# A change to a kernel

A Trainium2 kernel in raw Bass. Each change is traced through the code before it is run; then its result is given, and at the end why.

## The inputs

From the reference program:

~~~python
kernel_name = 'mk_decoder_preln_d1_seqx_r8_63ef2a'
~~~

The reference program's inputs, by name, type and shape:

~~~text
x: float32 [16, 256, 128]
ctx_1024: float32 [16, 64, 128]
mask_1x1xSxS2_ik0: int32 [1, 1, 256, 64]
L0_attn_ln_g: float32 [128]
L0_attn_ln_b: float32 [128]
L0_attn_W_in: float32 [512, 128]
L0_attn_W_x: float32 [96, 256]
L0_attn_W_dt: float32 [256, 64]
L0_attn_b_dt: float32 [256]
L0_attn_W_out: float32 [128, 256]
L0_attn_conv_w: float32 [256, 1, 4]
L0_attn_conv_b: float32 [256]
L0_attn_A_log: float32 [256, 16]
L0_attn_D_param: float32 [256]
L0_attn_alpha: float32 [1]
L0_xattn_w_q: float32 [128, 128]
L0_xattn_b_q: float32 [128]
L0_xattn_w_k: float32 [128, 128]
L0_xattn_b_k: float32 [128]
L0_xattn_w_v: float32 [128, 128]
L0_xattn_b_v: float32 [128]
L0_xattn_w_o: float32 [128, 128]
L0_xattn_b_o: float32 [128]
L0_ffn_W1: float32 [8, 128, 512]
L0_ffn_b1: float32 [8, 512]
L0_ffn_W2: float32 [8, 512, 128]
L0_ffn_b2: float32 [8, 128]
L0_ffn_Wg: float32 [128, 8]
L0_ffn_bg: float32 [8]
~~~

## The kernel

This version passes the check below. Parts that the changes do not touch are left out, as marked.

~~~python
import concourse.bass as bass
from concourse import mybir
from contextlib import ExitStack
ALU = mybir.AluOpType
ACT = mybir.ActivationFunctionType
BF16 = mybir.dt.bfloat16
F32 = mybir.dt.float32
I32 = mybir.dt.int32
U32 = mybir.dt.uint32
AX = mybir.AxisListType
P = 128
BATCH, SEQ, D = 16, 256, 128
DI, NST, DTR, TAPS = 256, 16, 64, 4
KEYS, HEADS, HD = 64, 16, 8
EXPERTS, HID = 8, 512
NB = 2
TOK = NB * SEQ
NTT = TOK // P
ROUNDS = BATCH // NB
DT = DI // P
NC = 4
CHUNKS = NB * NST // NC
STEPS = CHUNKS * DT
RING = 4
LAG = 2
BCR = 4
# ... lines 27 to 29 left out
HC = HID // P
EPS = 1e-5
ROWS = BATCH * SEQ
GT = 2
GROUP = GT * P
SPARE = EXPERTS * GROUP
SPLIT = 6
# ... lines 37 to 44 stand in the diff
MASKED = -1e30
class Part:
    def __init__(self, first, last, base, group):
        self.first, self.last, self.base, self.group = first, last, base, group
        self.region = (last - first) * TOK
        self.most = self.region // GROUP
        self.groups = 2 * self.region // GROUP + EXPERTS - 1
PARTS = [Part(0, SPLIT, 0, 0)]
PARTS.append(Part(SPLIT, ROUNDS, EXPERTS * PARTS[0].region + SPARE, PARTS[0].groups))
GROUPS = PARTS[0].groups + PARTS[1].groups
BEFORE = 3
# ... lines 56 to 58 left out
class Marks:
    def __init__(self, sem, names):
        self.sem, self.names = sem, names.split()
    def at(self, name, r):
        return r * len(self.names) + self.names.index(name) + 1
    def all(self, r):
        return (r + 1) * len(self.names)
def decoder(nc, x, ctx_in, mask, ln_g, ln_b, W_in, W_x, W_dt, b_dt, W_out, conv_w, conv_b, A_log, D_param,
            alpha, w_q, b_q, w_k, b_k, w_v, b_v, w_o, b_o, W1, b1, W2, b2, Wg, bg,
            c_ident, c_center, c_mean, c_pick, c_pickmax, c_blk, c_iota, out):
    with ExitStack() as es:
        def sb(name, shape, dt=F32):
            return es.enter_context(nc.sbuf_tensor(name, shape, dt))
        def ps(name, shape, dt=F32):
            return es.enter_context(nc.psum_tensor(name, shape, dt))
        def sem(name):
            return es.enter_context(nc.semaphore(name))
        ident = sb("ident", [P, P])
# ... lines 77 to 100 left out
        b1T = sb("b1T", [P, EXPERTS * HC])
# ... lines 102 to 134 left out
        xh = sb("xh", [P, 2, DT, TOK])
# ... lines 136 to 138 left out
        soft = sb("soft", [P, DT, TOK])
        dtm = sb("dtm", [P, 2, DT, TOK])
        xres = sb("xres", [P, 2, TOK])
        dA = sb("dA", [P, RING, NC, SEQ])
        prod = sb("prod", [P, RING, NC, SEQ])
# ... lines 144 to 187 left out
        hot = sb("hot", [P, 2, 2 * NTT + 1, EXPERTS], BF16)
# ... lines 189 to 195 left out
        over = xT[:, 0:EXPERTS * PARTS[0].most].rearrange("p (e g) -> p e g", e=EXPERTS)
        past = xn[:, 0:PARTS[0].groups * EXPERTS].rearrange("p (g e) -> p g e", e=EXPERTS)
        pasts = xn2[:, 0:PARTS[0].groups * EXPERTS].rearrange("p (g e) -> p g e", e=EXPERTS)
        expert = sb("expert", [P, GROUPS])
        start = sb("start", [P, PARTS[0].groups])
# ... lines 201 to 221 stand in the diff
        U = Rp[:, 0:2, :, :].rearrange("p a n s -> p (a n) s")
        DTX = Rp[:, 2, :, :]
        mscratch = Rp[:, 0, :, :].rearrange("p n s -> p (n s)")[:, 0:NB * QT * HEADS].rearrange("p (t h) -> p t h", h=HEADS)
        Y = ps("Y", [P, DT, SEQ])
        Mb = ps("Mb", [P, DT, 512])
        M = [Mb[:, d, :] for d in range(DT)]
        T = [ps("T0", [P, 512]), ps("T1", [P, 512])]
# ... lines 229 to 235 stand in the diff
        Gates = [M[1][:, 0:NTT * (EXPERTS + 1)], Yf[:, 0:NTT * (EXPERTS + 1)]]
        Counts = [M[0][:, 0:(NTT + 1) * EXPERTS], Yf[:, 0:(NTT + 1) * EXPERTS]]
# ... lines 238 to 247 left out
        Ap = Marks(sem("Ap"), "tr cen var cv0 cv1 rs0 rs1 wx dt")
        Aa = Marks(sem("Aa"), "xT sq ln rs ln2 rs2 h0 xh0 xh1 sr0 sr1 xd az ea L")
# ... lines 250 to 255 left out
        s_xres = sem("s_xres")
        s_bcs = sem("s_bcs")
        s_bc = [sem(f"s_bc{i}") for i in range(BCR)]
        s_dx = sem("s_dx")
        s_ex = sem("s_ex")
        s_u = sem("s_u")
        s_sc = sem("s_sc")
        s_pd = sem("s_pd")
        s_fd = sem("s_fd")
        s_ns = sem("s_ns")
        s_gy = sem("s_gy")
        s_wo = sem("s_wo")
        s_x1 = sem("s_x1")
        Tp = Marks(sem("Tp"), "kv cen var q " + " ".join(f"s{i}a s{i}b" for i in range(NB * QT)) + " m st00 st01 st10 st11 o wo")
        Ta = Marks(sem("Ta"), "KT V sq ln rs q m e00 e01 e10 e11 ld rd x2")
        Tv = Marks(sem("Tv"), "xq " + " ".join(f"mx{i}a mx{i}b" for i in range(NB * QT)) + " ma mb mc me n")
# ... lines 272 to 277 left out
        Fp = Marks(sem("Fp"), "g pf")
        Fa = Marks(sem("Fa"), "ln rs e")
        Fv = Marks(sem("Fv"), "nm lg mn " + " ".join(f"{w}{t}" for w in "ti" for t in range(NTT)) + " pk hot pos bs ch sf")
# ... lines 281 to 285 left out
        s_kp = sem("s_kp")
        s_kv = sem("s_kv")
# ... lines 288 to 298 stand in the diff
        s_xg = sem("s_xg")
        s_ua = sem("s_ua")
        s_ub = sem("s_ub")
        s_ra = sem("s_ra")
        s_rb = sem("s_rb")
        s_dn = sem("s_dn")
        s_ys = sem("s_ys")
        s_acc = [sem(f"s_acc{i}") for i in range(FINAL)]
        s_y = [sem(f"s_y{i}") for i in range(YR)]
        s_wt = sem("s_wt")
        s_e = [sem(f"s_e{i}") for i in range(FINAL)]
# ... lines 310 to 353 left out
        def rounds(body):
            for r in range(ROUNDS):
                for k in range(STEPS):
                    body(r, k)
        def lasts(slot, first, last):
            for n in range(first, min(last, LASTS)):
                slot(ROUNDS + n // STEPS, n % STEPS)
        def slots_of(j):
            return BEFORE + 2 * j, BEFORE + 2 * j + 1
        def group_of(r, k):
            return ((r - ROUNDS) * STEPS + k - BEFORE) // 2
        def ahead(r):
            return r + 2 < ROUNDS, r + 1 < ROUNDS
# ... lines 367 to 372 stand in the diff
            return k // (STEPS // NB), (k // DT) % (NST // NC), k % DT
        @block.sync
        def _(sp):
            for dst, src in first_loads:
                sp.dma_start(dst, src, allow_slow_non_contiguous=True).then_inc(s_first, 16)
            def load_x(r):
                if r:
                    sp.wait_ge(Ap.sem, Ap.at("tr", r - 1))
# ... lines 381 to 384 left out
            def store_x2(r):
                sp.wait_ge(Ta.sem, Ta.all(r))
                sp.dma_start(x2d[r, :, :, :], x2).then_inc(s_x2, 16)
            def store_first_bc():
                sp.wait_ge(Ha.sem, Ha.at("xd", 0))
                sp.dma_start(bcd[0, 0, :, :, :].rearrange("o n s -> (o n) s"), xdb[DTR + 1:DTR + 1 + 2 * NST, 0:SEQ]).then_inc(s_bcs, 16)
                sp.wait_ge(s_bcs, 16)
            def store_bc(r):
                sp.wait_ge(Aa.sem, Aa.at("xd", r))
                b = 0 if r else 1
                sp.dma_start(bcd[r % 2, b:, :, :, :].rearrange("b o n s -> (o n) b s"),
                             xdb[DTR + 1:DTR + 1 + 2 * NST, late_half(r)].rearrange("p (b s) -> p b s", b=NB - b)).then_inc(s_bcs, 16)
# ... lines 397 to 404 left out
            def blank_rows(r):
# ... lines 406 to 410 left out
                for h in range(2):
                    sp.dma_start(rows.rearrange("e (p h k) c -> h p e (k c)", h=2, k=2)[h],
                                 blank[:, :, :].rearrange("p k c -> p (k c)").unsqueeze(1).to_broadcast([P, EXPERTS, 2 * ROW])).then_inc(s_bl[r], 16)
            def blank_spare(r):
                n = SPARE // (2 * P)
                at = PARTS[part_of(r)].base + EXPERTS * PARTS[part_of(r)].region
                sp.dma_start(xsd[at:at + SPARE, :].rearrange("(n p k) c -> p n (k c)", n=n, k=2),
                             blank[:, :, :].rearrange("p k c -> p (k c)").unsqueeze(1).to_broadcast([P, n, 2 * ROW])).then_inc(s_bl[r], 16)
# ... lines 419 to 429 left out
            for r in range(ROUNDS):
# ... lines 431 to 435 left out
                    store_x2(r - 2)
                load_bc(r, 6)
# ... lines 438 to 444 stand in the diff
                    load_bc(r + 1, 1)
                    if r + 3 < ROUNDS:
                        load_x(r + 3)
                    load_bc(r + 1, 2)
                    load_bc(r + 1, 3)
# ... lines 450 to 471 stand in the diff
                sp.dma_start(ys[c][:, i * n:(i + 1) * n, :], src).then_inc(s_e[i], 16)
            def load_residual(i):
                n = ROUNDS // FINAL
                if i == 0:
                    sp.wait_ge(Tp.sem, Tp.at("o", ROUNDS - 1))
                sp.wait_ge(s_x2, 16 * n * (i + 1))
                sp.dma_start(acc[:, i * n * NTT:(i + 1) * n * NTT, :].rearrange("p (r t) c -> p r (t c)", t=NTT),
                             x2d[i * n:(i + 1) * n, :, :, :].rearrange("r p t c -> p r (t c)")).then_inc(s_acc[i], 16)
            def store_out(i):
                n = ROUNDS * NTT // FINAL
                sp.wait_ge(s_fin, 2 * n * (i + 1))
                sp.dma_start(od[i * n * P:(i + 1) * n * P, :].rearrange("(t p) d -> p t d", p=P), acc[:, i * n:(i + 1) * n, :]).then_inc(s_out, 16)
# ... lines 484 to 508 stand in the diff
                    load_results(*divmod(n, 2))
            for i in range(early):
                store_out(i)
            scattered(GROUPS)
            for i in range(early, FINAL):
# ... lines 514 to 517 left out
            sp.wait_ge(s_out, 16 * FINAL)
        @block.tensor
        def _(pe):
            def mm(o, l, r_, start=True, stop=True, **kw):
                return pe.matmul(o, l, r_, start=start, stop=stop, **kw)
            def turn_x(r):
                pe.wait_ge(s_x, 16 * (r + 1))
                if r:
                    pe.wait_ge(Av.sem, Av.all(r - 1))
                for t in range(NTT):
                    m = pe.transpose(M[1][:, t * P:(t + 1) * P], xin[:, t, :], ident[:, :])
                m.then_inc(Ap.sem, 1)
            def center_x(r):
                pe.wait_ge(Aa.sem, Aa.at("xT", r))
                if r >= 4:
                    pe.wait_ge(Fv.sem, Fv.at("pos", r - 4))
# ... lines 534 to 686 left out
                pe.wait_ge(Fv.sem, Fv.at("hot", r))
# ... lines 688 to 702 left out
            def slot(r, k):
                ln, nxt = ahead(r)
                prev, tail = behind(r)
# ... lines 706 to 737 left out
                        steps_in(r + 1)
                if prev and k == 5:
# ... lines 740 to 746 stand in the diff
                if prev:
                    if k == 8:
# ... lines 749 to 765 left out
            def drain(r, k):
                prev, tail = behind(r)
# ... lines 768 to 837 left out
            def body(r, k):
                sums(r, k)
                slot(r, k)
            def last(r, k):
                if k < LAG:
                    sums(r, k)
                drain(r, k)
            rounds(body)
            lasts(last, 0, BEFORE)
            free = {}
            for r in range(SPLIT, ROUNDS):
                free[group_of(r + 2, 4) + 3] = Fv.at("lg", r)
# ... lines 850 to 871 stand in the diff
                pe.wait_ge(s_rb, 2 * (j + 1))
                if j:
# ... lines 874 to 888 stand in the diff
                    tile_in(j + 2)
                lasts(drain, a, b)
                if j + 1 < GROUPS:
                    tile_up(j + 1)
                lasts(drain, b, b + 1)
                tile_down(j)
        @block.scalar
        def _(act):
            A = act.activation
            act.preload_act_table_set(EXP_LN)
            def square_x(r):
                act.wait_ge(Ap.sem, Ap.at("cen", r))
                A(sq[:, :], M[0], ACT.Square).then_inc(Aa.sem, 1)
            def inverse_roots_x(r):
                act.wait_ge(Ap.sem, Ap.at("var", r))
                A(rstd[:, :], M[1], ACT.Ln, bias=epsc[:, 0:1]).then_inc(Aa.sem, 1)
                act.wait_ge(Aa.sem, Aa.at("ln", r))
                A(rstd[:, :], rstd[:, :], ACT.Exp, scale=-0.5).then_inc(Aa.sem, 1)
                A(sq[:, :], M[1], ACT.Ln, bias=epsc[:, 1:2], scale=1.0 + EPS).then_inc(Aa.sem, 1)
                act.wait_ge(Aa.sem, Aa.at("ln2", r))
                A(sq[:, :], sq[:, :], ACT.Exp, scale=-0.5).then_inc(Aa.sem, 1)
            def att_square(r):
                act.wait_ge(Tp.sem, Tp.at("cen", r))
                A(sqt[:, :], T[0][:, :], ACT.Square, bias=ncbo[:, 0:1]).then_inc(Ta.sem, 1)
# ... lines 913 to 962 left out
            def first_half():
                half = slice(0, SEQ)
# ... lines 965 to 1067 left out
            def slot(r, k):
                ln, nxt = ahead(r)
                prev, tail = behind(r)
# ... lines 1071 to 1117 left out
            def drain(r, k):
                prev, tail = behind(r)
# ... lines 1120 to 1156 left out
            def copy_weights(first, last):
                for i in range(first, last):
# ... lines 1159 to 1161 left out
                    if i == SCALED:
                        A(dst, v, ACT.Copy, scale=alph[:, 0:1]).then_inc(s_tc, 1)
                    elif isinstance(dst, int):
                        A(wxT[:, dst, 0:DTR], v[:, 0, 0:DTR], ACT.Copy)
                        A(wxT[:, dst, DTR + 1:], v[:, 0, DTR:], ACT.Copy).then_inc(s_tc, 1)
                    else:
                        A(dst, v, ACT.Copy).then_inc(s_tc, 1)
# ... lines 1169 to 1175 left out
            def body(r, k):
                g = r * STEPS + k + 3
                if g < ROUNDS * STEPS:
                    decays(*divmod(g, STEPS))
                slot(r, k)
            rounds(body)
            lasts(drain, 0, BEFORE)
            def tile_in(j):
# ... lines 1184 to 1196 stand in the diff
                a, b = slots_of(j)
                tile_relu(j)
                if j + 2 < GROUPS:
                    tile_in(j + 2)
                lasts(drain, a, b + 1)
                if j == PARTS[1].group:
# ... lines 1203 to 1205 left out
        def _(pool):
            TT = pool.tensor_tensor
            def residual(r):
# ... lines 1209 to 1211 left out
                TT(xres[:, r % 2, :], xT[:, :], xn[:, :], ALU.add).then_inc(s_xres, 1)
            def times_c(r, k):
                g = r * STEPS + k
                pool.wait_ge(s_sc, g + 1)
                if g >= RING:
                    pool.wait_ge(s_ns, g - RING + 1)
                TT(prod[:, k % RING, :, :], hst[:, k % RING, :, :], BC[:, (k // 2) % BCR, 1, :, :], ALU.mult).then_inc(s_pd, 1)
            def fold(r, k):
                pool.wait_ge(s_pd, r * STEPS + k + 1)
# ... lines 1221 to 1230 left out
            def row_ids(r):
                if r:
                    pool.wait_ge(s_xs, 16 * 2 * NTT * r)
                pool.tensor_copy(x2o[:, :, ID], ids[:, r, :]).then_inc(Fg.sem, 1)
            def picks(r):
                pool.wait_ge(Fv.sem, Fv.at(f"i{NTT - 1}", r))
                TT(gaps[:, r * NTT:(r + 1) * NTT], top[:, :, 1], top[:, :, 0], ALU.subtract).then_inc(Fg.sem, 1)
                pool.tensor_copy(x2o[:, :, E0], topi[:, :, 0]).then_inc(Fg.sem, 1)
            def row_slots(r):
                pool.wait_ge(Fv.sem, Fv.at("sf", r))
                if r:
                    pool.wait_ge(s_xs, 16 * 2 * NTT * r)
                pool.tensor_copy(slots[:, :, :], slotf[:, :, :]).then_inc(Fg.sem, 1)
            def scatter(r, n):
                t, c = divmod(n, 2)
                if n == 0:
                    pool.wait_ge(s_bl[r], 32 + 16 * (r in (0, SPLIT)))
                    pool.wait_ge(Fg.sem, Fg.at("sl", r))
                    pool.wait_ge(Fa.sem, Fa.at("rs", r))
                    pool.wait_ge(Ta.sem, Ta.at("x2", r))
                pool.indirect_dma_start(out=xsd[:, :], out_offset=bass.IndirectOffsetOnAxis(ap=slots[:, c, t:t + 1], axis=0),
                                        in_=x2o[:, t, :], in_offset=None).then_inc(s_xs, 16)
            def slot(r, k):
                ln, nxt = ahead(r)
                prev, tail = behind(r)
# ... lines 1256 to 1266 stand in the diff
                        scatter(r - 2, 2)
# ... lines 1268 to 1273 stand in the diff
                    if k == 6:
                        scaled_logits(r - 2)
# ... lines 1276 to 1288 left out
            pool.iota(counti[:, :], [[1, PARTS[0].groups + 1]], base=0, channel_multiplier=0).then_inc(s_id0, 1)
# ... lines 1290 to 1296 left out
            for d in range(DT):
                pool.tensor_scalar(diagD[:, d, :], ident[:, :], dpar[:, d:d + 1], None, ALU.mult).then_inc(s_dg, 1)
            residual(0)
            folds = ((), (0,), (1, 2), (), (3, 4), (5,), (), (6, 7), (8,), (), (9,), (10,), (11, 12), (13,), (14,), (15,))
            def body(r, k):
                tail = behind(r)[1]
                times_c(r, k)
# ... lines 1304 to 1312 stand in the diff
                slot(r, k)
            rounds(body)
            lasts(drain, 0, BEFORE)
# ... lines 1316 to 1322 stand in the diff
            for j in range(GROUPS):
                a, b = slots_of(j)
                if j:
                    tile_back(j - 1)
                lasts(drain, a, b + 1)
            tile_back(GROUPS - 1)
        @block.vector
        def _(v):
# ... lines 1331 to 1349 left out
            def normed(r):
                v.wait_ge(Aa.sem, Aa.at("rs", r))
                v.tensor_tensor(xn[:, :], M[0], rstd[:, :], ALU.mult).then_inc(Av.sem, 1)
            def normed_input(r):
                v.wait_ge(Aa.sem, Aa.at("rs2", r))
                v.scalar_tensor_tensor(xn2[:, :], M[0], lng[:, 0:1], sq[:, :], ALU.mult, ALU.mult).then_inc(Av.sem, 1)
            def steps(r):
                v.wait_ge(Aa.sem, Aa.at("L", r))
                part = late_half(r)
                v.scalar_tensor_tensor(dtm[:, r % 2, :, part], Mb[:, :, part], 0.0, soft[:, :, part], ALU.max, ALU.add).then_inc(Av.sem, 1)
            def first_steps():
                v.wait_ge(Ha.sem, Ha.at("L", 0))
                half = slice(0, SEQ)
                v.scalar_tensor_tensor(dtm[:, 0, :, half], Mb[:, :, half], 0.0, soft[:, :, half], ALU.max, ALU.add).then_inc(Hv.sem, 1)
            def steps_x(r, b):
# ... lines 1365 to 1368 left out
                if r or b:
                    v.wait_ge(s_u, r * STEPS + b * (STEPS // 2))
                half = slice(b * SEQ, (b + 1) * SEQ)
                v.tensor_tensor(DTX[:, :, :], dtm[:, r % 2, :, half], xh[:, r % 2, :, half], ALU.mult).then_inc(s_dx, 1)
            def inputs(r, k):
# ... lines 1374 to 1381 stand in the diff
                    v.wait_ge(s_dx, r * NB + b + 1)
                if r or k:
                    v.wait_ge(s_sc, r * STEPS + k)
                v.tensor_tensor(U, BC[:, (k // 2) % BCR, 0, :, :], DTX[:, d, :].unsqueeze(1).to_broadcast([P, NC, SEQ]),
                                ALU.mult).then_inc(s_u, 1)
            def scan(r, k):
                g = r * STEPS + k
                v.wait_ge(s_ex, g + 1)
                v.wait_ge(s_u, g + 1)
                if g >= RING:
                    v.wait_ge(s_pd, g - RING + 1)
                v.tensor_tensor_scan(hst[:, k % RING].rearrange("p n s -> p (n s)"), dA[:, k % RING].rearrange("p n s -> p (n s)"),
                                     U.rearrange("p n s -> p (n s)"), 0.0, ALU.mult, ALU.add).then_inc(s_sc, 1)
            def gate(r, b):
                v.wait_ge(s_ns, r * STEPS + 8 * (b + 1))
                if b == 0 and r:
                    v.wait_ge(s_wo, r)
                half = slice(b * SEQ, (b + 1) * SEQ)
                v.tensor_tensor(gy[:, :, half], Y[:, :, :], sres[:, r % 2, :, half], ALU.mult).then_inc(s_gy, 1)
            def att_normed(r):
                v.wait_ge(Ta.sem, Ta.at("rs", r))
                v.scalar_tensor_tensor(xq[:, :], T[0][:, :], ncbo[:, 0:1], rstdt[:, :], ALU.add, ALU.mult).then_inc(Tv.sem, 1)
# ... lines 1404 to 1424 left out
            def go(ins, name, r):
                ins.then_inc(Fv.sem, 1)
                v.wait_ge(Fv.sem, Fv.at(name, r))
            def logits(r):
                v.wait_ge(Fp.sem, Fp.at("g", r))
                got = Gates[part_of(r)].rearrange("p (t e) -> p t e", t=NTT)
                if r:
                    v.wait_ge(s_xs, 16 * 2 * NTT * r)
                v.tensor_copy(x2o[:, :, NM], got[:, :, EXPERTS]).then_inc(Fv.sem, 1)
                if r:
                    v.wait_ge(Fg.sem, Fg.at("nl", r - 1))
                v.tensor_copy(lg[:, :, :], got[:, :, 0:EXPERTS]).then_inc(Fv.sem, 1)
            def least(r):
# ... lines 1438 to 1440 left out
                v.tensor_reduce(lmin[:, :], nl[:, :, :], AX.X, ALU.min).then_inc(Fv.sem, 1)
            def select(r):
# ... lines 1443 to 1445 left out
                for t in range(NTT):
                    v.max(top[:, t, :], pr[:, t, :]).then_inc(Fv.sem, 1)
                v.wait_ge(Fv.sem, Fv.at(f"t{NTT - 1}", r))
                v.memset(idle[:, 1:2], 0.0)
                for t in range(NTT):
# ... lines 1451 to 1457 stand in the diff
                v.tensor_tensor(hot[:, :, NTT:2 * NTT, :], Picked[part_of(r)].unsqueeze(3).to_broadcast([P, 2, NTT, EXPERTS]), every,
                                ALU.is_equal).then_inc(Fv.sem, 1)
# ... lines 1460 to 1466 stand in the diff
                v.tensor_tensor(placed, got, from_.unsqueeze(1).to_broadcast([P, NTT + 1, EXPERTS]), ALU.add).then_inc(Fv.sem, 1)
                v.wait_ge(Fv.sem, Fv.at("pos", r))
                v.tensor_copy(base[:, r % 2, :], placed[:, NTT, :]).then_inc(Fv.sem, 1)
                v.tensor_tensor(chosen[:, :, :, :], hot[:, :, NTT:2 * NTT, :], placed[:, 0:NTT, :].unsqueeze(1).to_broadcast([P, 2, NTT, EXPERTS]),
                                ALU.mult).then_inc(Fv.sem, 1)
                v.wait_ge(Fv.sem, Fv.at("ch", r))
                if r:
                    v.wait_ge(Fg.sem, Fg.at("sl", r - 1))
                v.tensor_reduce(slotf[:, :, :], chosen[:, :, :, :], AX.X, ALU.add).then_inc(Fv.sem, 1)
            def middle(r, k):
                ln, nxt = ahead(r)
                prev, tail = behind(r)
                if r == 0 and k == 3:
                    steps(0)
                if r == 0 and k == 5:
                    normed(1)
                if nxt and k == (1 if r else 5):
                    normed_input(r + 1)
                if tail:
                    if k == 6:
                        logits(r - 2)
                    if k == 8:
                        least(r - 2)
                if k == 11 and r < ROUNDS:
                    gate(r, 0)
                if nxt and k == 12:
                    steps(r + 1)
                if prev and k == 13:
                    maxima(r - 1, 2)
                if k == 7 and r < ROUNDS:
                    steps_x(r, 1)
                if nxt and k == 15:
                    steps_x(r + 1, 0)
                if ln and k == 15:
                    normed(r + 2)
            def slot(r, k):
                ln, nxt = ahead(r)
                prev, tail = behind(r)
                if r == 0 and k in (1, 4):
                    routing_constants(k)
                if r == 0 and k == 0:
                    attention_scale()
                if prev and k == 2:
                    gate(r - 1, 1)
                if tail and k == 3:
# ... lines 1512 to 1518 stand in the diff
                        maxima(r - 1, k - 11)
# ... lines 1520 to 1526 stand in the diff
                if tail:
                    if k == 3:
# ... lines 1529 to 1578 left out
            def routing_constants(k):
                if k == 1:
                    v.tensor_copy(cwg[:, 0:EXPERTS], T[0][:, SEQ + 8:SEQ + 8 + EXPERTS]).then_inc(s_kv, 1)
                    for i, part in enumerate(PARTS):
                        v.tensor_scalar(first[:, i, :], iota[:, :], float(part.region), float(part.base), ALU.mult, ALU.add).then_inc(s_kv, 1)
                    v.wait_ge(s_id0, 4)
                    v.tensor_tensor_scan(tri[:, :], onesb[:, :], ident[:, :], 0.0, ALU.mult, ALU.add).then_inc(s_kv, 1)
                    v.wait_ge(s_kv, 4)
                    v.tensor_tensor(tri[:, :], tri[:, :], ident[:, :], ALU.subtract).then_inc(s_k, 1)
                else:
                    v.wait_ge(s_kp, 1)
# ... lines 1590 to 1601 stand in the diff
                    tabled[0] += 1
                    ins.then_inc(s_t, 1)
# ... lines 1604 to 1609 stand in the diff
                then(v.tensor_tensor(tiles[:, :], base[:, (part.last - 1) % 2, :], first[:, i, :], ALU.subtract))
                then(v.tensor_scalar(tiles[:, :], tiles[:, :], 1.0 / GROUP, None, ALU.mult))
                then(v.tensor_tensor(ov, tiles[:, :].unsqueeze(2).to_broadcast(each),
                                     countf[:, 0:part.most].unsqueeze(1).to_broadcast(each), ALU.is_gt))
                then(v.tensor_reduce(tiles[:, :], ov, AX.X, ALU.add))
                then(v.tensor_tensor_scan(upto[:, :], onesb[:, 0:EXPERTS], tiles[:, :], 0.0, ALU.mult, ALU.add))
                then(v.tensor_tensor(pa, countf[:, 0:n].unsqueeze(2).to_broadcast(wide), upto[:, :].unsqueeze(1).to_broadcast(wide),
                                     ALU.is_ge))
                then(v.tensor_tensor(ps_, pa, tiles[:, :].unsqueeze(1).to_broadcast(wide), ALU.mult))
                then(v.tensor_reduce(expert[:, at], pa, AX.X, ALU.add))
                then(v.tensor_reduce(start[:, 0:n], ps_, AX.X, ALU.add))
                then(v.tensor_tensor(start[:, 0:n], countf[:, 0:n], start[:, 0:n], ALU.subtract))
                then(v.tensor_scalar(start[:, 0:n], start[:, 0:n], float(GROUP), float(part.base), ALU.mult, ALU.add))
# ... lines 1623 to 1631 stand in the diff
                    m = v.tensor_scalar(xl[:, j % 2, i, :], xr[:, n, i, 0:D], xr[:, n, i, NM:NM + 1], xr[:, n, i, RS:RS + 1], ALU.add, ALU.mult)
# ... lines 1633 to 1640 stand in the diff
                if j >= 2:
# ... lines 1642 to 1653 stand in the diff
                v.reciprocal(wt[:, 0, :], lsum[:, :]).then_inc(s_wt, 1)
                v.wait_ge(s_wt, 1)
                v.tensor_tensor(wt[:, 1, :], gaps[:, :], wt[:, 0, :], ALU.mult).then_inc(s_wt, 1)
            def weights():
                v.wait_ge(s_wt, 3)
                v.tensor_scalar(wt[:, 0, :], wt[:, 1, :], 1.0, None, ALU.add).then_inc(s_wt, 1)
# ... lines 1660 to 1664 left out
            def results(i, c):
                n = ROUNDS * NTT // FINAL
                if c == 0:
                    v.wait_ge(s_e[i], 32)
                    v.wait_ge(s_acc[i], 16)
                for t in range(i * n, (i + 1) * n):
# ... lines 1671 to 1680 stand in the diff
                if j + 2 < GROUPS:
                    tile_norm(j + 2)
                if j:
                    tile_out(j - 1)
                lasts(drain, a, b + 1)
# ... lines 1686 to 1726 left out
~~~

## The check

Each version is built for the chip and then run in the instruction-level simulator with its race detector on. The run must end, and the outputs must be finite and agree with the reference within bounds. A version can fail by a data race, a semaphore race, a deadlock, NaN or inf, wrong values, a read of memory that it has not written, or a refusal by the build. The simulator fills memory that was never written with NaN and refuses most reads of bytes that still belong to an earlier tile. The race detector takes semaphore waits and drains, with what follows from them, as order. Queue order serves between TensorE's matmuls and transposes, except in the row-tile case below; on another engine it does not order a compute instruction's write after an earlier compute instruction's read, whatever the distance. It also counts as data races, when nothing orders them, two engines on one PSUM bank and 32-partition quadrant, reads included; two matmuls from different row tiles of one tiling mode into one bank and quadrant; and two Pool instructions in which different Q7 cores both read or both write the same 16 partitions, the cores being counted from each operand's start partition. A wait on an engine's compute instruction covers its earlier compute instructions. Most reads of SBUF or PSUM bytes last written under another tensor's name are refused, padding included.

## Change 1, to the kernel above

~~~diff
--- before.py
+++ after.py
@@ -37,8 +37,8 @@
 NM, RS, ID, E0 = D, D + 1, D + 2, D + 3
 ROW = D + 4
 NOWHERE = 1 << 20
-WR = 6
-XR = 7
+RINGS = 7
+REC = 2 * HID + HC + D
 YR = 4
 FINAL = 4
 EXP_LN = "natural_log_exp_and_others"
@@ -201,21 +201,20 @@
         table = sb("table", [P, 2, GROUPS], I32)
         xsd = nc.dram_tensor("xsd", (PARTS[1].base + EXPERTS * PARTS[1].region + SPARE, ROW), F32).ap()
         y2d = nc.dram_tensor("y2d", (2 * ROWS, D), F32).ap()
-        b1d = nc.dram_tensor("b1d", (P, EXPERTS, HC), F32).ap()
+        recs = nc.dram_tensor("recs", (EXPERTS, P, REC), F32).ap()
         bcf = BC[:, :, :, :, :].rearrange("p a o n s -> p (a o n s)")
-        w1r = bcf[:, 0:WR * HID].rearrange("p (a h) -> p a h", a=WR)
-        w2r = bcf[:, WR * HID:2 * WR * HID].rearrange("p (a j c) -> p a j c", a=WR, j=HC)
-        xr = bcf[:, 2 * WR * HID:2 * WR * HID + XR * GT * ROW].rearrange("p (a i c) -> p a i c", a=XR, i=GT)
-        pf = prod[:, :, :, :].rearrange("p a n s -> p (a n s)")
-        hid = pf[:, 0:2 * HC * GROUP].rearrange("p (a j t) -> p a j t", a=2, j=HC)
-        xg = pf[:, 2 * HC * GROUP:2 * HC * GROUP + 2 * GROUP].rearrange("p (a t) -> p a t", a=2)
-        yr = pf[:, 2 * (HC + 1) * GROUP:(2 * (HC + 1) + YR) * GROUP].rearrange("p (a i c) -> p a i c", a=YR, i=GT)
-        xl = pf[:, (2 * (HC + 1) + YR) * GROUP:(2 * (HC + 1) + YR + 2) * GROUP].rearrange("p (a i c) -> p a i c", a=2, i=GT)
+        rec = bcf[:, 0:RINGS * REC].rearrange("p (a c) -> p a c", a=RINGS)
+        w1r = rec[:, :, 0:HID]
+        w2r = rec[:, :, HID:2 * HID].rearrange("p a (j c) -> p a j c", j=HC)
+        b1r = rec[:, :, 2 * HID:2 * HID + HC]
+        b2r = rec[:, :, 2 * HID + HC:REC]
+        xr = dtm[:, :, :, :].rearrange("p a d t -> p (a d t)")[:, 0:RINGS * GT * ROW].rearrange("p (a i c) -> p a i c", a=RINGS, i=GT)
+        hid = xh[:, :, :, :].rearrange("p a d t -> p (a d t)")[:, 0:2 * HC * GROUP].rearrange("p (a j t) -> p a j t", a=2, j=HC)
+        xl = soft[:, 0, :].rearrange("p (a i c) -> p a i c", a=2, i=GT)
+        xg = soft[:, 1, :].rearrange("p (a t) -> p a t", a=2)
+        yr = prod[:, 0, :, :].rearrange("p n s -> p (n s)").rearrange("p (a i c) -> p a i c", a=YR, i=GT)
         late = sb("late", [P, 2, GT])
-        back = sb("back", [P, XR, GT], I32)
-        sf = soft[:, :, :].rearrange("p d t -> p (d t)")
-        b2r = sf[:, 0:WR * D].rearrange("p (a c) -> p a c", a=WR)
-        b1r = sf[:, WR * D:WR * (D + HC)].rearrange("p (a j) -> p a j", a=WR)
+        back = sb("back", [P, RINGS, GT], I32)
         acc = E[:, :, :, :].rearrange("p b g s -> p (b g s)").rearrange("p (t c) -> p t c", c=D)
         ys = [t[:, :, :, :].rearrange("p a n s -> p (a n s)").rearrange("p (t c) -> p t c", c=D) for t in (dA, hst)]
         Rp = ps("Rp", [P, 3, 2, SEQ])
@@ -229,7 +228,7 @@
         Up = [(Rp[:, 0, :, :], Rp[:, 1, :, :]), tuple(m.rearrange("p (j t) -> p j t", j=2) for m in M)]
         Down = Rp[:, 2, :, 0:D]
         Yf = Y[:, :, :].rearrange("p d s -> p (d s)")
-        Turned = Yf[:, 0:GROUP]
+        Turned = [M[0][:, 0:GROUP], M[1][:, 0:GROUP], Yf[:, 0:GROUP]]
         scratch = Rp[:, 0, :, :].rearrange("p n s -> p (n s)")
         Picked = [t[:, 0:2 * NTT].rearrange("p (c t) -> p c t", c=2) for t in (scratch, sqt)]
         Placed = [t[:, 0:(NTT + 1) * EXPERTS].rearrange("p (t e) -> p t e", e=EXPERTS) for t in (scratch, sq)]
@@ -288,11 +287,11 @@
         s_bk = sem("s_bk")
         s_bl = [sem(f"s_bl{r}") for r in range(ROUNDS)]
         s_xs = sem("s_xs")
-        s_b1 = sem("s_b1")
         s_x2 = sem("s_x2")
         s_tab = sem("s_tab")
-        s_in = [sem(f"s_in{i}") for i in range(WR)]
-        s_xr = [sem(f"s_xr{i}") for i in range(XR)]
+        s_rec = sem("s_rec")
+        s_in = [sem(f"s_in{i}") for i in range(RINGS)]
+        s_xr = [sem(f"s_xr{i}") for i in range(RINGS)]
         s_nm = sem("s_nm")
         s_late = sem("s_late")
         s_tt = sem("s_tt")
@@ -367,6 +366,8 @@
         def behind(r):
             return 1 <= r <= ROUNDS, 2 <= r <= ROUNDS + 1
         TRIO = ((0, 1), (4, 5)), ((2, 3), (6, 7))
+        def soon(r, k):
+            return k - 1 if r == ROUNDS - 1 else k
         def late_half(r):
             return slice(0 if r else SEQ, TOK)
         def step_of(k):
@@ -438,7 +439,13 @@
                 load_bc(r, 7)
                 if r == 0:
                     sp.wait_ge(s_tc, NTURN - 2)
-                    sp.dma_start(b1d[:, :, :].rearrange("p e j -> p (e j)"), b1T[:, :]).then_inc(s_b1, 16)
+                    sp.dma_start(recs[:, :, 2 * HID:2 * HID + HC].rearrange("e p j -> p e j"), b1T[:, :].rearrange("p (e j) -> p e j", j=HC)).then_inc(s_rec, 16)
+                    sp.dma_start(recs[:, :, 2 * HID + HC:REC], b2.unsqueeze(1).to_broadcast([EXPERTS, P, D])).then_inc(s_rec, 16)
+                if r < EXPERTS // 2:
+                    for e in (2 * r, 2 * r + 1):
+                        sp.dma_start(recs[e, :, 0:HID], W1[e, :, :]).then_inc(s_rec, 16)
+                        sp.dma_start(recs[e, :, HID:2 * HID].rearrange("p (j c) -> p j c", j=HC),
+                                     W2[e, :, :].rearrange("(j p) c -> p j c", p=P)).then_inc(s_rec, 16)
                 if r + 1 < ROUNDS:
                     store_bc(r + 1)
                     load_bc(r + 1, 0)
@@ -450,22 +457,22 @@
                 blank_rows(r)
                 if r in (0, SPLIT):
                     blank_spare(r)
-            def load_group(j):
-                i, n = j % WR, j % XR
+            def load_rows(j):
+                n = j % RINGS
                 part = PARTS[0 if j < PARTS[1].group else 1]
                 row = sp.value_load(table[0:1, 0, j:j + 1], min_val=part.base,
                                     max_val=part.base + EXPERTS * part.region + SPARE - GROUP)
-                e = sp.value_load(table[0:1, 1, j:j + 1], min_val=0, max_val=EXPERTS - 1)
-                if j >= WR:
-                    sp.wait_ge(s_ys, j - WR + 1)
-                if j >= XR:
-                    sp.wait_ge(s_y[(j - XR) % YR], 16 * GT * ((j - XR) // YR + 1))
+                if j >= RINGS:
+                    sp.wait_ge(s_nm, j - RINGS + 1)
+                    sp.wait_ge(s_late, 2 * (j - RINGS + 1))
                 sp.dma_start(xr[:, n, :, :].rearrange("p i c -> p (i c)"),
                              xsd[bass.ds(row, GROUP), :].rearrange("(p i) c -> p (i c)", i=GT)).then_inc(s_xr[n], 16)
-                sp.dma_start(w1r[:, i, :], W1[bass.ds(e, 1), :, :].rearrange("o c h -> c (o h)")).then_inc(s_in[i], 16)
-                sp.dma_start(w2r[:, i, :, :], W2[bass.ds(e, 1), :, :].rearrange("o (j p) c -> p (o j) c", p=P)).then_inc(s_in[i], 16)
-                sp.dma_start(b1r[:, i, :], b1d[:, bass.ds(e, 1), :].rearrange("p o j -> p (o j)")).then_inc(s_in[i], 16)
-                sp.dma_start(b2r[:, i, :], b2[bass.ds(e, 1), :].rearrange("o c -> (o c)").partition_broadcast(P)).then_inc(s_in[i], 16)
+            def load_weights(j):
+                n = j % RINGS
+                e = sp.value_load(table[0:1, 1, j:j + 1], min_val=0, max_val=EXPERTS - 1)
+                if j >= RINGS:
+                    sp.wait_ge(s_ys, j - RINGS + 1)
+                sp.dma_start(rec[:, n, :], recs[bass.ds(e, 1), :, :].rearrange("o p c -> p (o c)")).then_inc(s_in[n], 16)
             def load_results(i, c):
                 n = ROUNDS * NTT // FINAL
                 src = y2d[c * ROWS:(c + 1) * ROWS, :].rearrange("(p t) d -> p t d", p=P)[:, i * n:(i + 1) * n, :]
@@ -484,25 +491,39 @@
             def scattered(groups):
                 for i in range(YR):
                     sp.wait_ge(s_y[i], 16 * GT * len(range(i, groups, YR)))
+            sp.wait_ge(s_rec, 16 * (2 + 2 * EXPERTS))
+            sp.wait_ge(s_tab, 1)
+            words = BCR * 2 * NC * SEQ // BCR
+            for j in range(RINGS):
+                last = ((j + 1) * REC - 1) // words
+                if last == BCR - 1:
+                    break
+                sp.wait_ge(s_pd, ROUNDS * STEPS - DT * (BCR - 1 - last))
+                load_weights(j)
+            sp.wait_ge(s_xs, 16 * 2 * NTT * SPLIT)
+            sp.wait_ge(s_ex, ROUNDS * STEPS)
+            for n in range(j):
+                load_rows(n)
             sp.wait_ge(s_pd, ROUNDS * STEPS)
-            sp.wait_ge(s_ns, ROUNDS * STEPS)
-            sp.wait_ge(s_b1, 16)
-            sp.wait_ge(s_tab, 1)
-            sp.wait_ge(s_xs, 16 * 2 * NTT * SPLIT)
-            for j in range(PARTS[1].group):
-                load_group(j)
-                if j == WR + 1:
+            for n in range(j, RINGS):
+                load_weights(n)
+                load_rows(n)
+            for j in range(RINGS, PARTS[1].group):
+                load_rows(j)
+                load_weights(j)
+                if j == RINGS:
                     store_x2(ROUNDS - 2)
-                if j == 3 * WR:
+                if j == 3 * RINGS - 3:
                     store_x2(ROUNDS - 1)
-                if j > 3 * WR and j % 3 == 0 and j // 3 - WR <= FINAL:
-                    load_residual(j // 3 - WR - 1)
+                if j > 3 * RINGS - 3 and j % 3 == 0 and j // 3 - RINGS + 1 <= FINAL:
+                    load_residual(j // 3 - RINGS)
             sp.wait_ge(s_tab, 2)
             sp.wait_ge(s_xs, 16 * 2 * NTT * ROUNDS)
             early = SPLIT * FINAL // ROUNDS
             for j in range(PARTS[1].group, GROUPS):
-                load_group(j)
-                n = j - PARTS[1].group - WR + 1
+                load_rows(j)
+                load_weights(j)
+                n = j - PARTS[1].group - RINGS + 2
                 if n == 0:
                     scattered(PARTS[1].group)
                 if 0 <= n < 2 * early:
@@ -740,7 +761,7 @@
                     att_variance(r - 1)
                 if r < ROUNDS and k == 5:
                     direct(r, 0)
-                if tail and k == 11:
+                if tail and k == soon(r, 11):
                     places(r - 2)
                 if ln and k == 11:
                     turn_x(r + 2)
@@ -850,22 +871,26 @@
                 free[group_of(r + 2, 11) + 3] = Fv.at("pos", r)
             def tile_in(j):
                 pe.wait_ge(s_nm, j + 1)
-                if j:
+                if j == 0:
+                    pe.wait_ge(Fv.sem, Fv.at("pos", SPLIT - 1))
+                if j == 2:
+                    pe.wait_ge(s_gy, NB * ROUNDS)
+                if j > 2:
                     pe.wait_ge(s_xg, j)
                 if j in free:
                     pe.wait_ge(Fv.sem, free[j])
                 for i in range(GT):
-                    m = pe.transpose(Turned[:, i * P:(i + 1) * P], xl[:, j % 2, i, :], ident[:, :])
+                    m = pe.transpose(Turned[min(j, 2)][:, i * P:(i + 1) * P], xl[:, j % 2, i, :], ident[:, :])
                 m.then_inc(s_tt, 1)
             def tile_up(j):
-                pe.wait_ge(s_in[j % WR], 64 * (j // WR + 1))
+                pe.wait_ge(s_in[j % RINGS], 16 * (j // RINGS + 1))
                 pe.wait_ge(s_xg, j + 1)
                 for half, (filled, emptied) in enumerate(((s_ua, s_ra), (s_ub, s_rb))):
                     if j >= 2:
                         pe.wait_ge(emptied, 2 * (j - 1))
                     for i in range(HC // 2):
                         c = half * HC // 2 + i
-                        m = mm(Up[j % 2][half][:, i, :], w1r[:, j % WR, c * P:(c + 1) * P], xg[:, j % 2, :])
+                        m = mm(Up[j % 2][half][:, i, :], w1r[:, j % RINGS, c * P:(c + 1) * P], xg[:, j % 2, :])
                     m.then_inc(filled, 1)
             def tile_down(j):
                 pe.wait_ge(s_ra, 2 * (j + 1))
@@ -874,15 +899,13 @@
                     pe.wait_ge(s_ys, j)
                 for i in range(GT):
                     for c in range(HC):
-                        m = mm(Down[:, i, :], hid[:, j % 2, c, i * P:(i + 1) * P], w2r[:, j % WR, c, :], start=c == 0,
+                        m = mm(Down[:, i, :], hid[:, j % 2, c, i * P:(i + 1) * P], w2r[:, j % RINGS, c, :], start=c == 0,
                                stop=c == HC - 1)
                 m.then_inc(s_dn, 1)
-            pe.wait_ge(s_gy, NB * ROUNDS)
             tile_in(0)
             tile_in(1)
             pe.wait_ge(s_sc, ROUNDS * STEPS)
             tile_up(0)
-            pe.wait_ge(Fv.sem, Fv.at("pos", SPLIT - 1))
             for j in range(GROUPS):
                 a, b = slots_of(j)
                 if j + 2 < GROUPS:
@@ -1184,13 +1207,13 @@
                 act.wait_ge(s_tt, j + 1)
                 if j >= 2:
                     act.wait_ge(s_ub, j - 1)
-                A(xg[:, j % 2, :], Turned, ACT.Copy).then_inc(s_xg, 1)
+                A(xg[:, j % 2, :], Turned[min(j, 2)], ACT.Copy).then_inc(s_xg, 1)
             def tile_relu(j):
                 act.wait_ge(s_ua, j + 1)
                 if j >= 2:
                     act.wait_ge(s_dn, j - 1)
                 for i in range(HC // 2):
-                    A(hid[:, j % 2, i, :], Up[j % 2][0][:, i, :], ACT.Relu, bias=b1r[:, j % WR, i:i + 1]).then_inc(s_ra, 1)
+                    A(hid[:, j % 2, i, :], Up[j % 2][0][:, i, :], ACT.Relu, bias=b1r[:, j % RINGS, i:i + 1]).then_inc(s_ra, 1)
             tile_in(0)
             tile_in(1)
             for j in range(GROUPS):
@@ -1256,11 +1279,11 @@
                 if tail:
                     if k == 7:
                         row_ids(r - 2)
-                    if k == 8:
+                    if k == (9 if r == ROUNDS - 1 else 8):
                         picks(r - 2)
                 if nxt and k == 8:
                     residual(r + 1)
-                if tail:
+                if tail and r < ROUNDS - 1:
                     if k == 13:
                         scatter(r - 2, 1)
                     if k == 14:
@@ -1268,6 +1291,9 @@
                     if k == 15:
                         for n in range(3, 2 * NTT):
                             scatter(r - 2, n)
+                elif tail and k >= 11:
+                    for n in ((0,), (1, 2), (3, 4), (5, 6), (7,))[k - 11]:
+                        scatter(r - 2, n)
             def drain(r, k):
                 prev, tail = behind(r)
                 if tail:
@@ -1304,9 +1330,9 @@
                 if tail:
                     if k == 5:
                         scaled_logits(r - 2)
-                    if k == 12:
+                    if k == soon(r, 12):
                         row_slots(r - 2)
-                    if k == 13:
+                    if k == 13 and r < ROUNDS - 1:
                         scatter(r - 2, 0)
                 for f in folds[k]:
                     fold(r, f)
@@ -1316,7 +1342,7 @@
             def tile_back(j):
                 pool.wait_ge(s_ys, j + 1)
                 for i in range(GT):
-                    at = back[:, j % XR, i:i + 1]
+                    at = back[:, j % RINGS, i:i + 1]
                     pool.indirect_dma_start(out=y2d[:, :], out_offset=bass.IndirectOffsetOnAxis(ap=at, axis=0),
                                             in_=yr[:, j % YR, i, :], in_offset=None, bounds_check=2 * ROWS - 1,
                                             oob_is_err=False).then_inc(s_y[j % YR], 16)
@@ -1374,8 +1400,10 @@
                 b, c, d = step_of(k)
                 if r and k == 14:
                     v.wait_ge(Tv.sem, Tv.at("me", r - 1))
-                if r >= 2 and k in (11, 13):
-                    v.wait_ge(Fv.sem, Fv.at("hot" if k == 11 else "ch", r - 2))
+                if r >= 2 and k == soon(r, 10) + 1:
+                    v.wait_ge(Fv.sem, Fv.at("hot", r - 2))
+                if r >= 2 and k == soon(r, 12) + 1:
+                    v.wait_ge(Fv.sem, Fv.at("ch", r - 2))
                 if d == 0:
                     v.wait_ge(s_bc[(k // 2) % BCR], 16 * (r * (CHUNKS // BCR) + k // 2 // BCR + 1))
                 if c == 0:
@@ -1451,7 +1479,7 @@
                     v.max_index(topi[:, t, :], top[:, t, :], pr[:, t, :]).then_inc(Fv.sem, 1)
                 v.wait_ge(Fv.sem, Fv.at(f"i{NTT - 1}", r))
                 if r + 2 < ROUNDS:
-                    v.wait_ge(s_sc, (r + 2) * STEPS + 11)
+                    v.wait_ge(s_sc, (r + 2) * STEPS + soon(r + 2, 10) + 1)
                 v.tensor_copy(Picked[part_of(r)], topi[:, :, 0:2].rearrange("p t c -> p c t")).then_inc(Fv.sem, 1)
                 v.wait_ge(Fv.sem, Fv.at("pk", r))
                 every = iota[:, :].unsqueeze(1).unsqueeze(1).to_broadcast([P, 2, NTT, EXPERTS])
@@ -1460,7 +1488,7 @@
             def places(r):
                 v.wait_ge(Fp.sem, Fp.at("pf", r))
                 if r + 2 < ROUNDS:
-                    v.wait_ge(s_sc, (r + 2) * STEPS + 13)
+                    v.wait_ge(s_sc, (r + 2) * STEPS + soon(r + 2, 12) + 1)
                 got = Counts[part_of(r)].rearrange("p (t e) -> p t e", e=EXPERTS)
                 placed = Placed[part_of(r)]
                 from_ = first[:, part_of(r), :] if r in (0, SPLIT) else base[:, 1 - r % 2, :]
@@ -1512,7 +1540,7 @@
                     normalise(r - 2)
                 if prev and k == 9:
                     att_normed(r - 1)
-                if tail and k == 10:
+                if tail and k == soon(r, 10):
                     select(r - 2)
                 if prev:
                     if k in (11, 12):
@@ -1520,7 +1548,7 @@
                     if k == 13:
                         maxima(r - 1, 3)
                         split_max(r - 1)
-                if tail and k == 12:
+                if tail and k == soon(r, 12):
                     places(r - 2)
             def drain(r, k):
                 prev, tail = behind(r)
@@ -1590,12 +1618,6 @@
                     v.tensor_copy(wowg[:, :], T[1][:, 0:EXPERTS + 1]).then_inc(s_k, 1)
                     v.tensor_scalar(ncbo[:, :], T[1][:, P:P + 1], -1.0, None, ALU.mult).then_inc(s_k, 1)
                     v.wait_ge(s_k, 3)
-            def body(r, k):
-                inputs(r, k)
-                middle(r, k)
-                scan(r, k)
-                slot(r, k)
-            rounds(body)
             tabled = [0]
             def group_table(i):
                 def then(ins):
@@ -1604,6 +1626,9 @@
                     v.wait_ge(s_t, tabled[0])
                 part = PARTS[i]
                 n = part.groups
+                v.wait_ge(s_xres, ROUNDS)
+                v.wait_ge(Aa.sem, Aa.all(ROUNDS - 1))
+                v.wait_ge(Ap.sem, Ap.all(ROUNDS - 1))
                 each, wide = [P, EXPERTS, part.most], [P, n, EXPERTS]
                 at = slice(part.group, part.group + n)
                 ov, pa, ps_ = over[:, :, 0:part.most], past[:, 0:n, :], pasts[:, 0:n, :]
@@ -1623,9 +1648,17 @@
                 then(v.scalar_tensor_tensor(table[:, 0, at], expert[:, at], float(part.region), start[:, 0:n], ALU.mult, ALU.add))
                 then(v.tensor_scalar(table[:, 1, at], expert[:, at], float(EXPERTS - 1), None, ALU.min))
                 v.sem_inc(s_tab, 1)
+            def body(r, k):
+                inputs(r, k)
+                middle(r, k)
+                scan(r, k)
+                slot(r, k)
+                if (r, k) == (ROUNDS - 1, 12):
+                    group_table(0)
+            rounds(body)
             def tile_norm(j):
-                n = j % XR
-                v.wait_ge(s_xr[n], 16 * (j // XR + 1))
+                n = j % RINGS
+                v.wait_ge(s_xr[n], 16 * (j // RINGS + 1))
                 if j >= 2:
                     v.wait_ge(s_tt, j - 1)
                 for i in range(GT):
@@ -1633,8 +1666,8 @@
                 m.then_inc(s_nm, 1)
                 v.tensor_scalar(late[:, j % 2, :], xr[:, n, :, E0], expert[:, j:j + 1], float(ROWS), ALU.not_equal, ALU.mult).then_inc(s_late, 1)
                 v.wait_ge(s_late, 2 * j + 1)
-                if j >= XR:
-                    v.wait_ge(s_y[(j - XR) % YR], 16 * GT * ((j - XR) // YR + 1))
+                if j >= RINGS:
+                    v.wait_ge(s_y[(j - RINGS) % YR], 16 * GT * ((j - RINGS) // YR + 1))
                 v.tensor_tensor(back[:, n, :], late[:, j % 2, :], xr[:, n, :, ID], ALU.add).then_inc(s_late, 1)
             def tile_relu(j):
                 v.wait_ge(s_ub, j + 1)
@@ -1642,12 +1675,12 @@
                     v.wait_ge(s_dn, j - 1)
                 for i in range(HC // 2):
                     c = HC // 2 + i
-                    v.tensor_scalar(hid[:, j % 2, c, :], Up[j % 2][1][:, i, :], b1r[:, j % WR, c:c + 1], 0.0, ALU.add, ALU.max).then_inc(s_rb, 1)
+                    v.tensor_scalar(hid[:, j % 2, c, :], Up[j % 2][1][:, i, :], b1r[:, j % RINGS, c:c + 1], 0.0, ALU.add, ALU.max).then_inc(s_rb, 1)
             def tile_out(j):
                 v.wait_ge(s_dn, j + 1)
                 if j >= YR:
                     v.wait_ge(s_y[j % YR], 16 * GT * (j // YR))
-                v.tensor_tensor(yr[:, j % YR, :, :], Down, b2r[:, j % WR, :].unsqueeze(1).to_broadcast([P, GT, D]), ALU.add).then_inc(s_ys, 1)
+                v.tensor_tensor(yr[:, j % YR, :, :], Down, b2r[:, j % RINGS, :].unsqueeze(1).to_broadcast([P, GT, D]), ALU.add).then_inc(s_ys, 1)
             def softmax_gaps():
                 v.wait_ge(Fa.sem, Fa.all(ROUNDS - 1))
                 v.wait_ge(Fg.sem, Fg.all(ROUNDS - 1))
@@ -1671,10 +1704,10 @@
                     if c:
                         v.wait_ge(s_fin, 2 * n * i + t - i * n + 1)
                     v.scalar_tensor_tensor(acc[:, t, :], ys[c][:, t, :], wt[:, c, t:t + 1], acc[:, t, :], ALU.mult, ALU.add).then_inc(s_fin, 1)
-            group_table(0)
-            lasts(drain, 0, BEFORE)
+            lasts(drain, 0, BEFORE - 1)
             tile_norm(0)
             tile_norm(1)
+            lasts(drain, BEFORE - 1, BEFORE)
             for j in range(GROUPS):
                 a, b = slots_of(j)
                 tile_relu(j)
~~~

### Trace

1. Hunks in order.
- Constants: WR and XR become RINGS=7; REC=2*512+4+128=1156.
- Views: `rec` on BC; `xr` on dtm; `hid` on xh; `xl` and `xg` on soft; `yr` on prod[:,0]; DRAM `recs` replaces b1d.
- PSUM: `Turned` becomes three regions, M[0], M[1], Yf.
- Semaphores: s_b1 goes, s_rec comes, s_in has 7 entries.
- `soon` moves select, places, row_slots and the Counts matmul one step earlier in round 7.
- sp: the recs stores; load_group split into load_rows and load_weights, with early loads.
- PE: waits moved inside tile_in. Act: the new Turned. Pool: scatters at k=11..15 of round 7, picks at 9.
- Vector: group_table(0) runs at (7,12) with three new waits; tile_norm(0), (1) run before drain slot (8,2).

2. Sizes. rec: 7*1156=8092 of BC's 4*2*4*256=8192. xr: 7*2*132=1848 of dtm's 2048. hid: 2*4*256=2048, exactly xh. xl and xg are 512 words each, one soft row each. yr: 4*256=1024, exactly prod[:,0]. SBUF does not grow: `back` keeps 7 slots.

3. Is recs complete before use? Round 0 issues two stores (b1, b2); rounds 0..3 issue 2 experts*2 DMAs, so 16. Total 18*16=288. `sp.wait_ge(s_rec, 16 * (2 + 2 * EXPERTS))` is 288, the only wait, at the full count. Columns 0:512, 512:1024, 1024:1028 and 1028:1156 tile the record. The b2 source repeats through a broadcast, and the Trainium skill's DMA page permits a repeating source; each destination element is named once. The b1 store keeps runs of four contiguous words.

4. Early weight loads into BC. words=2048. `last` for j=0..5: 1155→0, 2311→1, 3467→1, 4623→2, 5779→2, 6935→3, break with j=5. Waits: 128-6=122, 124, 124, 126, 126. BC slot 0 is last read at k=8,9 (counts to 122), slot 1 at k=10,11 (124), slot 2 at k=12,13 (126). Is the vector read of BC[..,0] covered? times_c waits s_sc, whose scan waits s_u. Covered. Slots 5, 6 follow s_pd 128.

5. xr over dtm. Readers: the decays on act and steps_x on vector. The wait `s_ex` 128 covers act. The vector's last steps_x(7,1) stands in middle(7,7); the decay into a reused dA slot must follow an earlier scan (that wait is in left-out lines), so the s_ex chain passes scan(7,11). Closed as far as printed lines go.

6. hid, xl, xg, yr. The first hid write is after s_ua 1; PE before it waited `s_sc` 128 and had issued its own xh reads. xl: the last soft reader is steps(7) on vector, queue order alone not enough; a later `v.wait_ge(s_dx, ...)` waits on a later vector instruction and covers it. xg on act is reached by s_nm, s_tt. yr on prod slot 0 is written after s_dn, after all PE sums, which rest on the folds. These engine-side accesses to one tensor are new views, not new names, so padding is not in question.

7. Ring reuse. load_rows(7) waits s_nm 1 and s_late 2; group 0's reads of xr are the norms, `late` and `back`, the last being s_late's second increment. load_weights(7) waits s_ys 1; tile_out(0) is the last reader of b2r and follows s_dn, hence both relus and the up matmuls. s_in now takes 16 a trip; tile_up waits 16*(j//7+1), one DMA in flight per semaphore. `back` at j=7 waits s_y[0] at 32; group 4's increment there cannot have come, as tile_out(4) follows tile_norm(7). Holds.

8. group_table(0) at (7,12). over, past, pasts lie on xT, xn, xn2 (96, 248, 248 of 512 columns). Readers: pool residual (s_xres 8, issued at (6,8)), PE (Ap.all(7)), act (Aa.all(7)). steps(7) at vector (6,12) already needed "L" of round 7, so these do not block. base for round 5 is written in places(5), now in slot (7,11), before the table. normed and normed_input for later rounds do not exist. Does s_tab stall sp on something a round still needs? Its round loop is over by then.

9. Round 7 schedule and Rp[:,0]. select(5) is in slot (7,9); it waits s_sc 112+10=122, scan(7,9) done. inputs(7,10) waits "hot". places(5) in slot (7,11) waits 124; inputs(7,12) waits "ch". So scratch and U alternate cleanly. Round 6 gives soon=k, the old 11 and 13.

10. Could the shift deadlock? Pool at 9 waits i3, having issued times_c(9); vector slot 9 needs s_pd only to step 5. PE slot 10 waits hot(5), produced at vector slot 9. Pool at k=11 stops in row_slots(5) for "sf" before fold 10; vector must pass gate(7,0), s_ns 120, needing folds to 7 only, and maxima(6,0), whose score matmuls PE must have issued without fold 10. PE sums(7,11) needs step 9, whose fold ran at pool k=10. The exact k of the score matmuls is left out; if they stood in PE slot 12 a cycle would arise. This remains the open spot. Increment order within Fv, Fg and Fp is unchanged.

11. scatter(5,n) now runs in slots 11..15, eight in all: (0),(1,2),(3,4),(5,6),(7). It still follows row_slots in body(7,11) by `Fg.at("sl", r)`, and covers picks. Fa "rs" and Ta "x2" of round 5 come from act lines left out. s_xs 768 cannot be met by round 6, because row_ids(6) and row_slots(6) wait 768 first.

12. Turned. tile_in(0) writes M[0] after pos(5), the last Counts reader. tile_in(1) writes M[1]; the Gates readers are vector (before pos) and act, if its Fa "ln" reads there, covered through Fa rs → scatter → s_xs → s_xr → s_nm. tile_in(2) uses Yf; does the lost `s_xg` 2 wait matter? Yf is protected by s_gy 16, xl by tile_norm's s_tt. tile_up(1) overwrites M[0] and M[1] only after `s_xg` 2. From j=3, s_xg j guards Yf as before, and `free` keeps its keys 3, 7, and so on.

13. Tail order. vector tile_norm(0) needs s_xr, from sp, from s_xs 768 and s_ex, none from drain (8,2). gate(7,1), if in (8,2), follows and feeds s_gy before PE's tile_in(2). PE's drain (8,2) waiting for s_gy would only be delayed. store_x2(6) stays at j=7, (7) at 18, residuals with j//3-7 match the old index, and n=j-group-5 as before.

14. Weighing. No fault is shown by the printed lines. The riskiest new access is the weight DMA into BC during round 7, closed by `sp.wait_ge(s_pd, ROUNDS * STEPS - DT * (BCR - 1 - last))`. The residual risk is a deadlock in the shifted round 7 through unseen PE or act slots, then an unseen reader of the reused views. The forecast is a pass.

Verdict before the run: it passes the check (chance of passing: 77 in 100).

### Result

The version passed the check.

## Why change 1 passed

A near version deadlocked:

~~~text
DeadlockException: Deadlock detected!
simulate(): machine quiescent with 31 timeline(s) still parked — deadlock:
  core 0 I-302: parked on SemWait { wait: SyncWait { sync_type: semaphore, id: 163, ant_name: Some("s_tab"), wait_mode: sem_ge_imm, wait_value: Some(1), wait_reg: None }, receive_overhead_ns: 0 }
  core 0 I-3555: parked on SemWait { wait: SyncWait { sync_type: semaphore, id: 135, ant_name: Some("Tv"), wait_mode: sem_ge_imm, wait_value: Some(86), wait_reg: None }, receive_overhead_ns: 29 }
[cut]
~~~

From that version to this one:

~~~diff
--- before.py
+++ after.py
@@ -1401,6 +1401,8 @@
                 if r and k == 14:
                     v.wait_ge(Tv.sem, Tv.at("me", r - 1))
-                if r >= 2 and k in (11, 13):
-                    v.wait_ge(Fv.sem, Fv.at("hot" if k == 11 else "ch", r - 2))
+                if r >= 2 and k == soon(r, 10) + 1:
+                    v.wait_ge(Fv.sem, Fv.at("hot", r - 2))
+                if r >= 2 and k == soon(r, 12) + 1:
+                    v.wait_ge(Fv.sem, Fv.at("ch", r - 2))
                 if d == 0:
                     v.wait_ge(s_bc[(k // 2) % BCR], 16 * (r * (CHUNKS // BCR) + k // 2 // BCR + 1))
@@ -1478,5 +1480,5 @@
                 v.wait_ge(Fv.sem, Fv.at(f"i{NTT - 1}", r))
                 if r + 2 < ROUNDS:
-                    v.wait_ge(s_sc, (r + 2) * STEPS + 11)
+                    v.wait_ge(s_sc, (r + 2) * STEPS + soon(r + 2, 10) + 1)
                 v.tensor_copy(Picked[part_of(r)], topi[:, :, 0:2].rearrange("p t c -> p c t")).then_inc(Fv.sem, 1)
                 v.wait_ge(Fv.sem, Fv.at("pk", r))
@@ -1487,5 +1489,5 @@
                 v.wait_ge(Fp.sem, Fp.at("pf", r))
                 if r + 2 < ROUNDS:
-                    v.wait_ge(s_sc, (r + 2) * STEPS + 13)
+                    v.wait_ge(s_sc, (r + 2) * STEPS + soon(r + 2, 12) + 1)
                 got = Counts[part_of(r)].rearrange("p (t e) -> p t e", e=EXPERTS)
                 placed = Placed[part_of(r)]
~~~

The change moves `select(5)` to vector slot (7,9) and `places(5)` to slot (7,11). Both wait on `s_sc`, which the vector engine's own scans increment. By slot (7,9) it has issued scans 0 to 121, so at most 122 can be reached. `soon(r + 2, 10) + 1` is 10 for round 7, giving 112 + 10 = 122.

The near version kept `(r + 2) * STEPS + 11`, which is 123. Only `scan(7, 10)` supplies that, and it stands later in the same instruction stream. The vector therefore waits for itself. `group_table(0)` at (7,12) is never reached, so `s_tab` stays at 0, as the first parked wait shows. The `Tv` wait for 86 fits: with 14 names a round (likely, since `QT` is not printed), 86 is `mx0a` of round 6, due in slot (7,11). The message is cut, and the part shown does not name the vector's own wait.

The old `+ 13` in `places` would block likewise, at 125 against 124 (not run). The first hunk moves the "hot" and "ch" waits to k=10 and k=12, ahead of `inputs` rewriting `U`, which shares `Rp[:, 0]` with `Picked` and `Placed`. Before the change, the slots at k=10 and k=12 matched 11 and 13. The rule, that an in-order engine cannot wait on its own later increment, comes from the code.

On a chip. No chip run of this version is shown, and a pass in the simulator leaves that open.

The trace in hindsight. The forecast was right. Step 9 decided it: 122 with `scan(7,9)` done, 124 for `places`, and the "hot" and "ch" waits before the next write of `U`. Steps 4, 8 and 13 recount correctly: waits of 122, 124, 124, 126, 126; table views of 96, 248 and 248 words; residual index j//3-7.

Step 10 left open whether the score matmuls stand in PE slot 12; the pass settles that no such cycle exists. Steps 5, 11, 12 and 13 leaned on left-out decay, act and gate lines, and the pass bears them out for the simulator. Step 9 gave the right counts without saying that the old constants would make the vector wait on itself.

To carry over. When work moves to an earlier slot, recompute each wait in it that counts the same engine's own increments: the value must not exceed what that engine has already issued. Then move the waits that guard the shared scratch by the same amount.
